# A change to a kernel

A Trainium2 kernel in raw Bass. Each change is traced through the code before it is run; then its result is given, and at the end why.

## The inputs

From the reference program:

~~~python
kernel_name = 'mk_gps_d2_gnn_r16_dc8b11'
~~~

The reference program's inputs, by name, type and shape:

~~~text
x: float32 [6250, 256]
src: int32 [106250]
dst: int32 [106250]
edge_attr_4: float32 [106250, 4]
edge_attr_8: float32 [106250, 8]
node_vec1: float32 [6250, 1]
L0_gnn_W: float32 [256, 256]
L0_gnn_att_src: float32 [4, 64]
L0_gnn_att_dst: float32 [4, 64]
L0_gnn_bias: float32 [256]
L0_mix_w_qkv: float32 [256, 768]
L0_mix_b_qkv: float32 [768]
L0_mix_kln_g: float32 [32]
L0_mix_kln_b: float32 [32]
L0_mix_vln_g: float32 [32]
L0_mix_vln_b: float32 [32]
L0_mix_w1: float32 [256, 256]
L0_mix_b1: float32 [256]
L0_mix_w2: float32 [256, 256]
L0_mix_b2: float32 [256]
L0_ffn_Wr: float32 [256, 8]
L0_ffn_br: float32 [8]
L0_ffn_W1: float32 [8, 256, 512]
L0_ffn_b1: float32 [8, 512]
L0_ffn_W2: float32 [8, 512, 256]
L0_ffn_b2: float32 [8, 256]
L0_ffn_gamma: float32 [256]
L0_ffn_beta: float32 [256]
L1_gnn_sc_w0: float32 [64, 64]
L1_gnn_sc_w1: float32 [64, 64]
L1_gnn_lin1_w0: float32 [64, 64]
L1_gnn_lin1_w1: float32 [64, 64]
L1_gnn_fc_w1: float32 [8, 64]
L1_gnn_fc_w2: float32 [64, 256]
L1_gnn_lin2_w00: float32 [64, 64]
L1_gnn_lin2_w01: float32 [64, 64]
L1_gnn_lin2_w10: float32 [64, 64]
L1_gnn_lin2_w11: float32 [64, 64]
L1_mix_Wqkv: float32 [1536, 256]
L1_mix_Wout: float32 [256, 512]
L1_mix_bout: float32 [256]
L1_ffn_attention_mask: float32 [8, 1, 1, 256]
L1_ffn_wr: float32 [256, 1]
L1_ffn_br: float32 [1]
L1_ffn_w1: float32 [256, 1024]
L1_ffn_b1: float32 [1024]
L1_ffn_w2: float32 [1024, 256]
L1_ffn_b2: float32 [256]
~~~

## The kernel

This version passes the check below. Parts that the changes do not touch are left out, as marked.

~~~python
from contextlib import ExitStack, contextmanager
import concourse.bass as bass
from concourse import mybir
F32 = mybir.dt.float32
I32 = mybir.dt.int32
BF16 = mybir.dt.bfloat16
U32 = mybir.dt.uint32
U16 = mybir.dt.uint16
ALU = mybir.AluOpType
ACT = mybir.ActivationFunctionType
AX = mybir.AxisListType
N = 6250
# ... lines 13 to 18 left out
P = 128
GT = 5
GE = P * GT
FULL = E // GE
GROUPS = FULL + 1
TAIL = (E - FULL * GE) // GT
ETILES = GROUPS * GT
SLOTS = 6
# ... lines 27 to 34 left out
T1 = SUB * ST
GE1 = P * T1
FULL1 = E // GE1
GROUPS1 = FULL1 + 1
REPEATED = GROUPS1 * GE1 - E
QB1 = -(-GROUPS1 // NB)
SLOTS1 = QB1 * NB
PER = 5
LAST = PER * CHUNKS
# ... lines 44 to 72 left out
def blocks(eng, body):
    for u in range(SLOTS):
        body(u, u, u, u, None)
    with eng.Fori(1, CHUNKS + 1) as k:
        for r in range(SLOTS):
            body(k * SLOTS + r, r, SLOTS, SLOTS * CHUNKS + SLOTS - 1, k)
    for u in range(SLOTS * (CHUNKS + 1), GROUPS):
        body(u, u % SLOTS, u, u, None)
def turns(eng, body):
    m = 2 * PER
    for g in range(m):
        body(g, g, g, g, g // PER)
    with eng.Fori(1, LAST // m) as k:
        for r in range(m):
            body(k * m + r, r, m, LAST // m * m - 1, k * 2 + r // PER)
    for g in range(LAST // m * m, GROUPS1):
        body(g, g % m, g, g, g // PER)
def hold(eng, sem, value):
    eng.wait_ge(sem, value)
    eng.nop(nofuse=True)
# ... lines 93 to 114 left out
def front0(env, acc, den, iota, adst_all):
    nc, a, sem, ident, ones, stats = (env[k] for k in ("nc", "a", "sem", "ident", "ones", "stats"))
    srcI, dstRel, baseI, spanI, iotaI = (env[k] for k in ("srcI", "dstRel", "baseI", "spanI", "iotaI"))
# ... lines 118 to 120 left out
    with ExitStack() as ctx:
        sb = lambda n, s, d=F32: ctx.enter_context(nc.sbuf_tensor("f0_" + n, s, d))
# ... lines 123 to 133 left out
        st = sb("st", [QB, NB, GE], I32)
        stf = sb("stf", [QB, NB, GE])
        dstI = sb("dst_i", [P, ETILES], I32)
        tailM = sb("tail_m", [1, TAIL * GT], I32)
        tailF = sb("tail_f", [1, TAIL * GT])
        gm, gmt = sb("gm", [QB, NB, 2]), sb("gmt", [1, 2])
        grow, sp_ = sb("grow", [1, GROUPS]), sb("sp", [1, GROUPS])
# ... lines 141 to 144 left out
        s_w, s_dst, s_src, s_mm, s_row, s_dp, s_tb, s_zp = (
# ... lines 146 to 152 left out
        with nc.Block() as block:
            @block.sync
            def _(sp):
# ... lines 156 to 167 left out
                def store(u, s):
                    sp.wait_ge(s_xnT, u + 1)
                    sp.dma_start(env["xnT_d"][0][:, :, bass.ds(u * CH, CH)], xnT[:, s, :, :]).then_inc(s_sx[s], 16)
                    sp.wait_ge(s_hrow, 2 * u + 2)
                    rows_dma(sp, tab_v[u], hrow[:, s, :, :], s_st[s])
                def store_dst(n, u0, m):
                    sp.wait_ge(s_dp, n)
                    rows_dma(sp, dst_v[:, bass.ds(u0, m), :],
                             parts[:, 0:2 * m, :, :].rearrange("p (u t) i c -> p u (t i c)", t=2), s_tb)
                def step(u, s, lo, hi):
# ... lines 178 to 182 left out
                    elif lo == 9:
# ... lines 184 to 186 left out
                    if lo == 5:
                        sp.wait_ge(s_c, 1)
                        turned("src", srcI, s_src)
# ... lines 190 to 205 left out
            def _(pool):
# ... lines 207 to 209 left out
                nc.gpsimd.memset(srcI[:, FULL * GT:ETILES], 0)
# ... lines 211 to 231 left out
            def _(v):
# ... lines 233 to 260 left out
                def relative():
                    nc.vector.tensor_copy(dstT[:, 0:FULL * GT], dstI[:, 0:FULL * GT])
                    nc.vector.tensor_copy(dstT[0:TAIL, FULL * GT:ETILES], dstI[0:TAIL, FULL * GT:ETILES])
                    v.wait_ge(s_row, 1)
                    nc.vector.tensor_copy(grow[:, :], pR[0:1, 0:GROUPS])
                    nc.vector.tensor_copy(baseI[:, 0:GROUPS], pR[0:1, 0:GROUPS])
                    v.drain()
                    nc.vector.tensor_tensor(out=sp_[:, :], in0=pR[0:1, GROUPS:2 * GROUPS], in1=grow[:, :], op=ALU.subtract)
                    v.drain()
                    nc.vector.tensor_reduce(spanI[:, :], sp_[:, :], AX.X, ALU.max)
                    nc.vector.tensor_tensor(out=dstRel[:, 0:ETILES].rearrange("p (g j) -> p g j", j=GT),
                                            in0=dstT[:, :].rearrange("p (g j) -> p g j", j=GT),
                                            in1=pR[:, 0:GROUPS].unsqueeze(2).broadcast_to([P, GROUPS, GT]), op=ALU.subtract)
                def finish(u, s):
# ... lines 275 to 278 left out
                    nc.vector.tensor_copy(stats[:, bass.ds(u * 2, 2), :], rn[:, s, :, :])
                def split(t0, n, stored):
                    if stored is not None:
                        v.wait_ge(s_tb, stored)
                    left = adst_all[:, bass.ds(t0, n), H0:2 * H0]
# ... lines 284 to 314 left out
            def _(act):
# ... lines 316 to 327 left out
                def turn(u, s, lo):
# ... lines 329 to 331 left out
                    nc.scalar.copy(xnT[:, s, :, :], pT[:, s % 2, 0:2 * CH].rearrange("p (k n) -> p k n", k=2))\
                      .then_inc(s_xnT, 1)
                def rows(u, s, lo):
                    if lo >= 4:
                        hold(act, s_st[s], (u // 4) * 32)
                    for t in range(2):
                        hold(act, s_h, 2 * u + t + 1)
                        nc.scalar.copy(hrow[:, s, t, :], pH[0:R, t, 0:TAB0])
                        nc.scalar.copy(adst_all[:, bass.ds(2 * u + t, 1), :], pH[0:R, t:t + 1, C:C + 8]).then_inc(s_hrow, 1)
# ... lines 341 to 353 left out
            def _(pe):
# ... lines 355 to 372 left out
                def ranges():
                    pe.wait_ge(s_mm, 1)
                    for i in range(2):
                        to = pR[:, GROUPS * i:GROUPS * i + GROUPS]
                        nc.tensor.matmul(to[:, 0:FULL], ones[0:QB, :], gdiag[:, i, :, :].rearrange("q b n -> q (b n)"),
                                         start=True, stop=True)
                        last = nc.tensor.matmul(to[:, FULL:GROUPS], ones[0:1, :], gmt[:, i:i + 1], start=True, stop=True)
                    last.then_inc(s_row, 1)
# ... lines 381 to 404 left out
                nc.gpsimd.inc_swdge_sem(dma_sems, [16 * groups] * len(dma_sems), mode="sub")
                clear(pool, sems)
def one_hots(nc, env, iota, out, g):
    return nc.vector.tensor_tensor(
        out=out, in0=iota.unsqueeze(1).broadcast_to([P, GT, W]),
        in1=env["dstRel"][:, bass.ds(g * GT, GT)].unsqueeze(2).broadcast_to([P, GT, W]), op=ALU.is_equal)
def component_columns(t, k, h):
    n = 2 * k + h
    return t[:, 0:64] if n == 0 else t[:, 63 + n:252 + n + 1:3]
def edges0(env, acc, den, pI, adst_all):
    nc, a, sem, ident, ones = (env[k] for k in ("nc", "a", "sem", "ident", "ones"))
    srcI, baseI, g0, g0b = env["srcI"], env["baseI"], env["g0"], env["g0b"]
    pself = env["pself"]
    HD = 32
    LATE = SLOTS * (CHUNKS + 1)
    KEYS = [LATE + i for i in (2, 3, 6, 7, 8, 9)]
# ... lines 421 to 427 stand in the diff
        ohT = sb("ohT", [W, 2, GT, P], BF16)
        ee = sb("ee", [P, 6, GT, H0])
        lg = sb("lg", [P, GT, H0])
        p = sb("p", [P, 3, GT, D0])
        ohp = sb("ohp", [P, 3, GT, H0, W])
        wkv = env["wkv0"][:, :].rearrange("p (k n) -> p k n", k=3)
        xk = sb("xk", [128, 2, CH])
        sq = sb("sq", [R, 2 * C])
        kvb = sb("kvb", [R, 2 * C])
        ss, sd, ri = (sb(n, [R, 2, 16]) for n in ("ss", "sd", "ri"))
        kvn = sb("kvn", [R, 2, 4, 129])
        epst = sb("epst", [128, 1])
        pT = pb("pT", [128, 1024])
        pE = pb("pE", [P, 512])
        pU = pb("pU", [128, 2, 512])
        pKV, pS = pb("pKV", [128, 512]), pb("pS", [128, 512])
        iota = pI[:, 0:W]
        eq = pI[:, W:W + GT * W].rearrange("p (j n) -> p j n", n=W)
        s_row = env["s_rows"][0:GT]
        s_dw = [sem(f"e0_dw{i}") for i in range(SLOTS)]
        s_ix, s_oh, s_T, s_ohT, s_E, s_lg, s_ed, s_p, s_ohp, s_acc, s_add = (
            sem("e0_" + n) for n in ("ix", "oh", "T", "ohT", "E", "logits", "exponents", "p", "weighted", "acc", "added"))
# ... lines 450 to 465 left out
        wqT = env["wkv0"][:, 0:2 * C].rearrange("p (g n) -> p g n", g=2)
        wq = env["wkv0"][:, 2 * C:4 * C].rearrange("p (k n) -> p k n", k=2)
        m1 = wqkv[:, 0, 0:2 * C].rearrange("p (g n) -> p g n", g=2)
        kdiag, dcol = (wqkv[:, 1, C * i:C * i + C].rearrange("p (g n) -> p g n", g=2) for i in range(2))
        sA, kvT = (wqkv[:, 2, C * i:C * i + C].rearrange("p (g n) -> p g n", g=2) for i in range(2))
        s_fw = sem("fold_weights")
        s_f = {k: sem("fold_" + k) for k in ("wq", "qt", "qtc", "kd", "d", "dc", "kvT", "m", "mc", "g", "gc")}
        blank = sb("blank", [8 * T1, T1 // 2 * P])
        s_blank, s_zd, s_ew, s_kw, s_wo, s_t1, s_tc1 = (
            sem("ahead_" + n) for n in ("blank", "zeros", "weights", "key_weights", "out_weights", "turned", "copied"))
        s_td1 = [sem(f"ahead_stored{i}") for i in range(2)]
        s_am, s_amT, s_am1, s_amr, s_amrc, s_amb, s_gb = (
            sem("tab_" + n) for n in ("max", "T", "max1", "row", "row_copied", "broadcast", "self"))
        def one_pass():
            with nc.Block() as block:
# ... lines 481 to 498 stand in the diff
                              .then_inc(s_row[j], 16)
                    blocks(pool, step)
                @block.sync
                def _(sp):
                    def tables():
                        sp.dma_start(wqkv[:, 0:2, :], a["L0_mix_w_qkv"].rearrange("(k p) n -> p k n", p=128))\
                          .then_inc(s_qw, 16)
                        sp.dma_start(wqkv[:, 2, :], a["L0_mix_b_qkv"].rearrange("(o n) -> o n", o=1)
                                     .broadcast_to([128, 3 * C])).then_inc(s_qw, 16)
                    def turned_ahead():
                        for b in range(2):
                            sp.dma_start(wk1[:, b, :].rearrange("p (i k) -> p i k", i=4),
                                         a["L1_mix_Wqkv"].rearrange("(i p) k -> p i k", p=128)[:, 4 + 4 * b:8 + 4 * b, :])\
                              .then_inc(s_kw, 16)
                    def blanks():
# ... lines 514 to 530 left out
                    def edge_mlp():
                        sp.wait_ge(s_zd, 16)
                        for j in range(T1):
# ... lines 534 to 558 left out
                    def ahead(lo, hi):
                        if lo == SLOTS - 1:
# ... lines 561 to 570 left out
                        if lo == GROUPS - 1:
                            for i in range(2):
                                sp.wait_ge(s_td1[i], 48)
                            output_inputs()
                            sp.wait_ge(s_ew, 16 * (T1 + 8 + 7))
                    def step(g, s, lo, hi, k):
                        if lo == 1:
                            tables()
                        base = sp.value_load(baseI[0:1, bass.ds(g, 1)], min_val=0, max_val=N)
                        if lo >= SLOTS:
                            sp.wait_ge(s_E, g - SLOTS + 1)
                        sp.dma_start(dw[:, s, :], env["dst_tab"][bass.ds(base, W), :]).then_inc(s_dw[s], 16)
                        ahead(lo, hi)
                        if k is not None and s == 0:
                            sp.wait_ge(s_kv, 2 * k)
                            sp.dma_start(xk[:, :, :], env["xnT_d"][0][:, :, bass.ds((k - 1) * CH, CH)]).then_inc(s_xk, 16)
# ... lines 587 to 596 stand in the diff
                        hold(act, s_T, g + 1)
                        nc.scalar.copy(ohT[:, s % 2, :, :],
                                       pT[0:W, 0:P * GT].rearrange("p (j e) -> p j e", e=P))\
                          .then_inc(s_ohT, 1)
                    def store_turned(n):
                        b, k = n // 2, n % 2
                        to = (env["wkv1_d"][:, k, 512 * b:512 * b + 512] if n < 4 else
                              env["woT1_d"][:, 2 * k:2 * k + 2, :].rearrange("p k c -> p (k c)"))
                        act.wait_ge(s_tc1, n + 1)
                        act.dma_start(to, turned1[:, n % 2, :]).then_inc(s_td1[n % 2], 16)
                        if n == 1:
                            act.dma_start(wk1[:, 0, :].rearrange("p (k f) -> p k f", k=2),
                                          a["L1_mix_Wout"].rearrange("(k p) f -> p k f", p=128)).then_inc(s_wo, 16)
                    def step(g, s, lo, hi, k):
                        if lo == hi and lo - 1 in KEYS:
                            store_turned(KEYS.index(lo - 1))
                        if lo == 0:
                            for i in range(2):
                                turn(i, i, i)
                            act.wait_ge(s_gb, 1)
                            nc.scalar.activation(pself[:, :, :], g_[:, :, :], ACT.Exp)
                        if hi <= GROUPS - 3:
                            turn(g + 2, (s + 2) % SLOTS, lo + 2)
                        if k is not None and s in (0, 3):
                            act.wait_ge(s_kvb, 1)
                            hold(act, s_kvn, 2 * k + s // 3)
                            nc.scalar.copy(pKV[0:R, :], kvb[:, :]).then_inc(s_pb, 1)
                        if lo >= 3:
# ... lines 625 to 632 stand in the diff
                        if k is not None and s in (2, 5):
                            t = s // 5
                            hold(act, s_ss, 2 * k - 1 + t)
                            nc.scalar.activation(sd[:, t, :], ss[:, t, :], ACT.Sqrt, bias=epst[0:R, :], scale=1.0 / HD)\
                              .then_inc(s_sd, 1)
                        if lo == SLOTS - 1:
                            act.wait_ge(s_bp, 1)
                            nc.scalar.copy(kvb[:, :], pKV[0:R, :]).then_inc(s_kvb, 1)
                    blocks(act, step)
                @block.vector
                def _(v):
                    def bounds():
                        nc.vector.tensor_reduce(amax[:, :], adst_all[:, :, 0:H0].rearrange("p t c -> p c t"), AX.X, ALU.max)\
                          .then_inc(s_am, 1)
                        hots(0, 0, 0)
                        v.wait_ge(s_amT, 1)
# ... lines 649 to 687 left out
                    def hots(g, s, lo):
                        if lo >= SLOTS:
                            v.wait_ge(s_acc, g - SLOTS + 1)
                        one_hots(nc, env, iota, oh[:, s, :, :], g).then_inc(s_oh, 1)
                    def add(g, s):
                        base = v.value_load(baseI[0:1, bass.ds(g, 1)], min_val=0, max_val=N)
                        v.wait_ge(s_acc, g + 1)
                        for q in range(2):
                            w = acc[D0 * q:D0 * (q + 1), :, bass.ds(base, W)]
                            part = pU[D0 * q:D0 * (q + 1), s % 2, 0:4 * W].rearrange("p (k h n) -> p k h n", k=2, h=2)
                            nc.vector.tensor_tensor(out=w, in0=w, in1=part[:, :, q, :], op=ALU.add)
                        w = den[:, bass.ds(base, W)]
                        nc.vector.tensor_tensor(out=w, in0=w, in1=pU[0:H0, s % 2, 4 * W:5 * W], op=ALU.add).then_inc(s_add, 1)
                    def exponents(g, s, lo):
                        for j in range(GT):
                            v.wait_ge(s_row[j], 16 * (g + 1))
# ... lines 704 to 779 left out
                    def step(g, s, lo, hi, k):
# ... lines 781 to 790 left out
                        if hi <= GROUPS - 3:
                            hots(g + 2, (s + 2) % SLOTS, lo + 2)
# ... lines 793 to 799 left out
                        if lo >= 1:
                            weighted(g - 1, (s - 1) % SLOTS, lo - 1)
# ... lines 802 to 832 left out
                        if lo == GROUPS - 1:
# ... lines 834 to 842 left out
                def _(pe):
# ... lines 844 to 850 left out
                    def logits(g, s, lo):
                        pe.wait_ge(s_ohT, g + 1)
                        pe.wait_ge(s_dw[s], (g // SLOTS + 1) * 16)
# ... lines 854 to 859 left out
                    def sums(g, s, lo):
# ... lines 861 to 871 left out
                        last.then_inc(s_acc, 1)
# ... lines 873 to 877 left out
                    def key_weights(n):
# ... lines 879 to 881 left out
                        elif n == 2:
# ... lines 883 to 941 left out
                    def step(g, s, lo, hi, k):
# ... lines 943 to 960 left out
                        if hi <= GROUPS - 3:
                            turn(g + 2, (s + 2) % SLOTS, lo + 2)
                        if lo >= 2:
                            sums(g - 2, (s - 2) % SLOTS, lo - 2)
                        if hi <= GROUPS - 2:
                            logits(g + 1, (s + 1) % SLOTS, lo + 1)
                        if lo == SLOTS - 1:
# ... lines 968 to 985 left out
                        if lo == GROUPS - 1:
                            sums(g - 1, (s - 1) % SLOTS, lo - 1)
                            sums(g, s, lo)
                    blocks(pe, step)
        window_loop(env, iota, one_pass, s_row, GROUPS,
                    s_dw + [s_ix, s_oh, s_eq, s_T, s_ohT, s_E, s_lg, s_ed, s_p, s_ohp, s_acc, s_add,
# ... lines 992 to 994 left out
                    W, GROUPS)
# ... lines 996 to 1002 left out
def back0(env, acc, den):
# ... lines 1004 to 1007 left out
    with ExitStack() as ctx:
        sb = lambda n, s, d=F32: ctx.enter_context(nc.sbuf_tensor("b0_" + n, s, d))
# ... lines 1010 to 1015 left out
        ds_ = sb("ds", [H0, 2, CH])
# ... lines 1017 to 1039 left out
        def loaded(eng, u, q, lo):
            if q >= 2:
                eng.wait_ge(s_ld[q], (u // 4 + 1) * 80)
            elif lo >= 2:
                eng.wait_ge(s_ld[q], (u // 4) * 80)
        with nc.Block() as block:
            @block.sync
            def _(sp):
                def load(u, s):
                    rows_dma(sp, xt[s][:, :, :], x_v[u], s_ld[s])
                    rows_dma(sp, ht[s][:, :, :], tab_v[u], s_ld[s])
                    sp.dma_start(xnT[s][:, :, :], env["xnT_d"][0][:, :, bass.ds(u * CH, CH)]).then_inc(s_ld[s], 16)
# ... lines 1052 to 1054 left out
                def store_turned(u, s):
                    sp.wait_ge(s_xT, u + 1)
                    sp.dma_start(env["xnT_d"][1][:, :, bass.ds(u * CH, CH)], xT[:, s, :, :]).then_inc(s_sx[s], 16)
# ... lines 1058 to 1076 left out
            def _(act):
                def pick(u, s, lo):
                    if lo >= 2:
                        hold(act, s_U, u - 1)
                    nc.scalar.copy(us[:, s, :, :].rearrange("c k (t p) -> c k t p", t=2),
                                   acc[:, :, bass.ds(u * CH, CH)].rearrange("c k (p t) -> c k t p", t=2))
                    nc.scalar.copy(ds_[:, s, :].rearrange("h (t p) -> h t p", t=2),
                                   den[:, bass.ds(u * CH, CH)].rearrange("h (p t) -> h t p", t=2)).then_inc(s_us, 1)
# ... lines 1085 to 1151 left out
            def _(v):
                def scales(u, s, lo):
                    if lo >= 2:
                        v.wait_ge(s_xx, u - 1)
                    nc.vector.tensor_copy(sc[:, s, :, :], sc_all[:, bass.ds(u * 2, 2), :]).then_inc(s_sc, 1)
# ... lines 1157 to 1160 left out
                def finish(u, s):
# ... lines 1162 to 1165 left out
                    nc.vector.tensor_copy(stats[:, bass.ds(u * 2, 2), :], rn[:, s, :, :])
                def step(u, q, lo, hi):
# ... lines 1168 to 1198 left out
                    nc.vector.tensor_tensor(out=dn[:, :, :], in0=pH[0:R, s, 2 * CH:2 * CH + 2 * H0].rearrange("p (t h) -> p t h", t=2),
                                            in1=pself[:, bass.ds(u * 2, 2), :], op=ALU.add).then_inc(s_dn, 1)
                    nc.vector.tensor_tensor(
                        out=ya[:, :, :].rearrange("p t (h c) -> p t h c", h=H0),
                        in0=ht[q][:, :, 0:C].rearrange("p t (h c) -> p t h c", h=H0),
                        in1=pself[:, bass.ds(u * 2, 2), :].unsqueeze(3).broadcast_to([R, 2, H0, D0]), op=ALU.mult)
# ... lines 1205 to 1292 left out
def ffn0(env, z):
# ... lines 1294 to 1297 left out
    with ExitStack() as ctx:
        sb = lambda n, s, d=F32: ctx.enter_context(nc.sbuf_tensor("m_" + n, s, d))
# ... lines 1300 to 1322 left out
        st = z[0:QB1, 2, 0:NB * GE1].bitcast(I32).rearrange("q (b e) -> q b e", b=NB)
        gm = sb("gm", [QB1, 2, NB, SUB])
        at = [0]
        def part(parts, n):
            at[0] += n
            return z[0:parts, 3, at[0] - n:at[0]]
        stf = part(QB1, NB * GE1).rearrange("q (b e) -> q b e", b=NB)
        dstT, dstI, gB = part(P, SLOTS1 * T1), part(P, SLOTS1 * T1).bitcast(I32), part(P, SLOTS1 * SUB)
# ... lines 1331 to 1342 left out
        srcI, dstRel, gd = env["srcI"], env["dstRel"], env["gf1_d"]
        s_dst, s_src, s_mm, s_gd, s_row = (sem("m_" + n) for n in ("dst", "src", "minmax", "range", "range_rows"))
# ... lines 1345 to 1352 left out
        with nc.Block() as block:
            @block.sync
            def _(sp):
                def load(u, s):
                    rows_dma(sp, x1[:, s, :, :], x1_v[u], s_ld[s])
                    sp.dma_start(xnT[:, s, :, :], env["xnT_d"][1][:, :, bass.ds(u * CH, CH)]).then_inc(s_ld[s], 16)
# ... lines 1359 to 1370 left out
                def ranges_back():
                    sp.wait_ge(s_gd, 32)
                    sp.dma_start(grow[:, :, :], gd.rearrange("(o i) g -> o i g", o=1)).then_inc(s_row, 16)
                    sp.dma_start(gB[:, :], gd[0:1, :].broadcast_to([P, SLOTS1 * SUB])).then_inc(s_row, 16)
                def experts():
                    sp.wait_ge(s_e, 1)
                    es = [sp.value_load(ei[0:1, j:j + 1], min_val=0, max_val=E8 - 1) for j in range(2)]
                    for j, e in enumerate(es):
                        sp.dma_start(w1[:, j, :, :], a["L0_ffn_W1"][bass.ds(e, 1)].rearrange("e (k p) f -> p (e k) f", p=128))\
                          .then_inc(s_w1[j], 16)
                    for j, e in enumerate(es):
                        sp.dma_start(b1[:, j * NF // 2:(j + 1) * NF // 2],
                                     a["L0_ffn_b1"][bass.ds(e, 1)].rearrange("e (f p) -> p (e f)", p=128)).then_inc(s_b1, 16)
                    for j, e in enumerate(es):
                        sp.dma_start(w2[:, j * NF // 2:(j + 1) * NF // 2, :],
                                     a["L0_ffn_W2"][bass.ds(e, 1)].rearrange("e (f p) n -> p (e f) n", p=128))\
                          .then_inc(s_w2, 16)
                        sp.dma_start(b2[:, j, :], a["L0_ffn_b2"][bass.ds(e, 1)].broadcast_to([R, C])).then_inc(s_w2, 16)
# ... lines 1389 to 1404 left out
                def store(u, s):
# ... lines 1406 to 1408 left out
                    sp.dma_start(env["xnT_d"][2][:, :, bass.ds(u * CH, CH)], xT[:, s, :, :]).then_inc(s_sx[s], 16)
                def step(u, s, lo, hi):
# ... lines 1411 to 1413 left out
                    if lo == 0:
# ... lines 1415 to 1420 left out
                        sp.dma_start(srcI[:, 0:SLOTS1 * T1], a["src_tiles1"]).then_inc(s_src, 16)
# ... lines 1422 to 1442 left out
            def _(act):
# ... lines 1444 to 1449 left out
                def rows(u, s, lo):
# ... lines 1451 to 1453 left out
                    for t in range(2):
                        last = nc.scalar.activation(trow[:, s, t, :], pY[:, t * C:t * C + C], ACT.Copy,
                                                    scale=attr[:, bass.ds(u * 2 + t, 1)])
                    last.then_inc(s_row2, 1)
                def turn(u, s, lo):
# ... lines 1459 to 1462 left out
                    nc.scalar.copy(xT[:, s, :, :], pT[:, 0:2 * CH].rearrange("p (k n) -> p k n", k=2)).then_inc(s_xT, 1)
# ... lines 1464 to 1504 left out
            def _(v):
# ... lines 1506 to 1549 left out
                def relative():
                    v.wait_ge(s_row, 32)
                    nc.vector.tensor_copy(env["baseI"][:, :], grow[:, 0, :])
                    nc.vector.tensor_tensor(out=sp_[:, :], in0=grow[:, 1, :], in1=grow[:, 0, :], op=ALU.subtract)
                    nc.vector.tensor_tensor(out=dstRel[:, 0:SLOTS1 * T1].rearrange("p (g j) -> p g j", j=ST),
# ... lines 1555 to 1559 left out
                    nc.vector.memset(dstRel[:, FULL1 * T1:FULL1 * T1 + whole * ST], -1.0)
                    nc.vector.memset(dstRel[0:part, FULL1 * T1 + whole * ST:FULL1 * T1 + whole * ST + ST], -1.0)
# ... lines 1562 to 1585 left out
                def step(u, q, lo, hi):
# ... lines 1587 to 1595 left out
                    nc.vector.tensor_copy(sc[:, :, :], stats[:, bass.ds(u * 2, 2), :])
# ... lines 1597 to 1638 left out
                    nc.vector.tensor_copy(stats[:, bass.ds(u * 2, 2), :], rn[:, :, :])
# ... lines 1640 to 1699 left out
                    output(u, s, lo)
                    if lo >= 1:
                        turn(u - 1, (s + 1) % 2, lo - 1)
                    if lo >= 2:
                        rows(u - 2, s % 2, lo - 2)
                    if lo == CHUNKS - 1:
                        turn(u, s % 2, lo)
                        rows(u - 1, (s + 1) % 2, lo)
                        rows(u, s % 2, lo)
                sweep(pe, CHUNKS, step, 4)
def edges1(env, z):
    nc, a, sem, ident = (env[k] for k in ("nc", "a", "sem", "ident"))
    srcI, baseI = env["srcI"], env["baseI"]
    PAIRS = T1 // 2
    QW = SUB * W1
    HID = 512
# ... lines 1716 to 1722 stand in the diff
        esT = sb("esT", [8 * T1, 2, P])
        w1, w2 = env["e1_w1"], env["e1_w2"]
        hT = sb("hT", [128, 2, PAIRS, P])
        oh = sb("oh", [P, 2, T1, 4, W1])
        msg = sb("msg", [P, 2, T1, 8, 64])
        us = sb("us", [QW, 512])
        wkv = sb("wkv", [128, 2, 2 * HID])
        xk = env["m_gam"][:, :, 0:CH]
        kc, vc = (env[n][:, :].rearrange("p (i c) -> p i c", i=2) for n in ("keys", "values"))
        small = env["pself"][:, :, :].rearrange("p t h -> p (t h)")
        ssk, ssv, ab, sd, ri = (small[:, TILES + 16 * i:TILES + 16 * i + 16].rearrange("p (t h) -> p t h", t=2) for i in range(5))
        ta = small[:, TILES + 80:TILES + 88]
        pH = pb("pH", [128, 512])
        pT = pH[0:8 * T1, P * PAIRS:P * (PAIRS + 1)]
        pW, pU, pKV, pS = pb("pW", [P, 4, 512]), pb("pU", [128, 512]), pb("pKV", [128, 512]), pb("pS", [128, 512])
        iota = pW[:, 3, C:C + W1]
        eq = pW[:, 3, C + W1:C + W1 + T1 * W1].rearrange("p (j n) -> p j n", n=W1)
# ... lines 1740 to 1743 left out
        s_row = env["s_rows"][0:T1]
        s_es = [sem(f"e1_es{i}") for i in range(PER)]
        s_ix, s_T, s_esT, s_F, s_h, s_W, s_msg, s_eq, s_oh, s_acc, s_us, s_flip, s_add = (
            sem("e1_" + n) for n in ("ix", "T", "esT", "F", "silu", "W", "msg", "equal", "oh", "acc", "copied", "flip",
                                     "added"))
        s_wk, s_xk, s_kv, s_read, s_ab, s_sd, s_ri, s_vs, s_gram, s_cp = (
            sem("k1_" + n) for n in ("weights", "x", "products", "read", "squares", "deviations", "scales", "scaled",
                                     "gram", "kept"))
        s_wf, s_dT, s_M, s_m1, s_G, s_wl = (sem("g1_" + n) for n in ("weights", "masked", "M", "m1", "G", "later"))
        def region(i):
            n = 2 * (i % 2)
            return pW[:, n:n + 2, C * (i // 2):C * (i // 2) + C]
        def in_chunks(hi):
            return hi < LAST
        def behind_chunk(lo):
            return PER <= lo < LAST + PER
        def one_pass():
            with nc.Block() as block:
# ... lines 1762 to 1779 stand in the diff
                              .then_inc(s_row[j], 16)
                    turns(pool, step)
                @block.sync
                def _(sp):
                    def chunk(c):
                        sp.dma_start(xk[:, :, :], env["xnT_d"][2][:, :, bass.ds(c * CH, CH)]).then_inc(s_xk, 16)
                    def step(g, r, lo, hi, c):
                        s = r % PER
                        if lo >= PER:
                            sp.wait_ge(s_T, g - PER + 1)
                            sp.wait_ge(s_oh, g - PER + 1)
                        sp.dma_start(edges[:, s, :], a["edge_tiles1"][g]).then_inc(s_es[s], 16)
                        if lo == 1:
                            chunk(0)
                            sp.dma_start(wkv[:, :, :], env["wkv1_d"]).then_inc(s_wk, 16)
                        if in_chunks(hi) and lo >= PER and s == 3:
                            sp.wait_ge(s_kv, 4 * c)
                            chunk(c)
                        if lo == LAST + 1:
                            sp.wait_ge(s_kv, 4 * CHUNKS)
                            sp.dma_start(woT, env["woT1_d"]).then_inc(s_wf, 16)
                            sp.dma_start(wq, a["L1_mix_Wqkv"].rearrange("(i p) k -> p i k", p=128)[:, 0:4, :])\
                              .then_inc(s_wf, 16)
                            sp.dma_start(env["b1_wr"], a["L1_ffn_wr"].rearrange("k o -> o k").broadcast_to([R, C]))\
                              .then_inc(s_wl, 16)
                        if lo == GROUPS1 - 1:
                            sp.wait_ge(s_G, 1)
                            for u, (xt, xnT) in enumerate(second_inputs(env)):
                                rows_dma(sp, xt, env["chunk_view"](env["x_d"][1])[u], s_wl)
                                sp.dma_start(xnT, env["xnT_d"][2][:, :, u * CH:u * CH + CH]).then_inc(s_wl, 16)
                            sp.wait_ge(s_wl, 16 * 7)
# ... lines 1811 to 1820 stand in the diff
                        hold(act, s_T, g + 1)
                        nc.scalar.copy(esT[:, s % 2, :], pT).then_inc(s_esT, 1)
                    def silu(g, s, lo):
                        if lo >= 2:
                            hold(act, s_W, PAIRS * (g - 1))
                        hold(act, s_F, g + 1)
                        nc.scalar.activation(hT[:, s % 2, :, :],
                                             pH[:, 0:128 * PAIRS].rearrange("p (i e) -> p i e", e=128)[:, :, 0:P],
                                             ACT.Silu, scale=8.0 ** -0.5).then_inc(s_h, 1)
                    def copied(g, lo):
                        if lo >= 1:
                            hold(act, s_flip, g)
                        hold(act, s_acc, g + 1)
                        nc.scalar.copy(us[:, :], pU[0:QW, :]).then_inc(s_us, 1)
                    def squares(c, n, lo):
                        t, b = n // 2, n % 2
                        if lo >= PER:
                            hold(act, s_gram, 2 * c - 1 + t)
                        hold(act, s_kv, 4 * c + n + 1)
                        nc.scalar.copy((kc, vc)[b][0:R, t, :], pKV[0:R, :]).then_inc(s_cp, 1)
                        act.wait_ge(s_cp, 4 * c + n + 1)
                        for h in range(8):
                            head = pKV[0:R, 64 * h:64 * h + 64]
                            last = nc.scalar.activation(head, head, ACT.Square, accum_out=(ssk, ssv)[b][:, t, h:h + 1])
                        last.then_inc(s_read, 1)
                    def root(c, t):
                        hold(act, s_ab, 2 * c + t + 1)
                        nc.scalar.activation(sd[:, t, :], ab[:, t, :], ACT.Sqrt).then_inc(s_sd, 1)
                    def scaled(c, t):
                        hold(act, s_ri, 2 * c + t + 1)
                        hold(act, s_read, 4 * c + 2 * t + 2)
                        for h in range(8):
                            last = nc.scalar.activation(vc[0:R, t, 64 * h:64 * h + 64], vc[0:R, t, 64 * h:64 * h + 64],
                                                        ACT.Copy, scale=ri[:, t, h:h + 1])
                        last.then_inc(s_vs, 1)
                    def step(g, r, lo, hi, c):
                        q = r % PER
                        if lo == 0:
# ... lines 1859 to 1866 stand in the diff
                            squares(c, q - 1, lo)
                        if lo >= 1:
                            copied(g - 1, lo - 1)
                        if hi <= GROUPS1 - 2:
                            silu(g + 1, r + 1, lo + 1)
                        if behind_chunk(lo) and q == 0:
                            root(c - 1, 1)
                        if behind_chunk(lo) and q == 1:
                            scaled(c - 1, 1)
                        if in_chunks(hi) and q == 3:
                            root(c, 0)
                        if in_chunks(hi) and q == 4:
                            scaled(c, 0)
                        for n in range(2):
                            if lo == LAST + 7 + 2 * n:
                                act.wait_ge(s_M, n + 1)
                                nc.scalar.copy(kc[:, n, :], pKV[:, :]).then_inc(s_m1, 1)
                        if lo == LAST + 11:
                            act.wait_ge(s_G, 1)
                            nc.scalar.copy(env["g0"][:, :, :], pKV[:, :].rearrange("p (k c) -> p k c", k=2))
                        if lo == GROUPS1 - 1:
# ... lines 1888 to 1891 left out
                def _(v):
                    def base_of(g, i):
                        return v.value_load(baseI[0:1, bass.ds(g * SUB + i, 1)], min_val=0, max_val=N)
                    def add(g, lo, i, base):
# ... lines 1896 to 1899 left out
                        w = z[:, :, bass.ds(base, W1)]
# ... lines 1901 to 1911 left out
                    def step(g, r, lo, hi, c):
                        q, s = r % PER, r % 2
# ... lines 1914 to 1918 left out
                        nc.vector.tensor_tensor(
                            out=eq, in0=iota.unsqueeze(1).broadcast_to([P, T1, W1]),
                            in1=env["dstRel"][:, bass.ds(g * T1, T1)].unsqueeze(2).broadcast_to([P, T1, W1]),
                            op=ALU.is_equal).then_inc(s_eq, 1)
                        if lo >= 2:
                            v.wait_ge(s_acc, g - 1)
                        v.wait_ge(s_es[q], (c + 1) * 16)
                        v.wait_ge(s_eq, g + 1)
                        nc.vector.tensor_tensor(
                            out=oh[:, s, :, :, :], in0=eq.unsqueeze(2).broadcast_to([P, T1, 4, W1]),
                            in1=ea[:, q, :, :].unsqueeze(3).broadcast_to([P, T1, 4, W1]), op=ALU.mult).then_inc(s_oh, 1)
                        bases = []
                        for i in range(PAIRS):
# ... lines 1932 to 1934 left out
                            for j in (2 * i, 2 * i + 1):
                                v.wait_ge(s_row[j], 16 * (g + 1))
                            v.wait_ge(s_W, g * PAIRS + i + 1)
# ... lines 1938 to 1946 left out
                            last.then_inc(s_msg, 1)
# ... lines 1948 to 1963 left out
                        if lo == GROUPS1 - 1:
# ... lines 1965 to 1970 left out
                def _(pe):
                    def front(g, s, lo, c):
# ... lines 1973 to 1975 left out
                        nc.tensor.transpose(pT, edges[:, s, 0:8 * T1], ident[:, :])\
                          .then_inc(s_T, 1)
                    def first(g, r):
                        hold(pe, s_esT, g + 1)
                        for i in range(PAIRS):
# ... lines 1981 to 1983 left out
                    def second(g, r, lo, i):
                        if i == 0:
                            pe.wait_ge(s_h, g + 1)
                            if lo >= 1:
                                pe.wait_ge(s_msg, g * PAIRS)
                        elif i == 1:
                            pe.wait_ge(s_oh, g + 1)
                        else:
                            pe.wait_ge(s_msg, g * PAIRS + 1)
# ... lines 1993 to 1996 left out
                    def sums(g, r, lo, j):
                        if j == 0:
                            pe.wait_ge(s_msg, (g + 1) * PAIRS)
# ... lines 2000 to 2010 left out
                        if j == ST - 1:
                            last.then_inc(s_acc, 1)
# ... lines 2013 to 2056 left out
                    def step(g, r, lo, hi, c):
                        q = r % PER
# ... lines 2059 to 2065 left out
                        if hi <= GROUPS1 - 2:
                            front(g + 1, (q + 1) % PER, lo + 1, c + (1 if q == PER - 1 else 0))
# ... lines 2068 to 2072 left out
                        if hi <= GROUPS1 - 2:
# ... lines 2074 to 2086 left out
                        if lo == GROUPS1 - 1:
# ... lines 2088 to 2092 left out
        window_loop(env, env["iotaW"][:, :], one_pass, s_row, GROUPS1,
                    s_es + [s_ix, s_T, s_esT, s_F, s_h, s_W, s_msg, s_eq, s_oh, s_acc, s_us, s_flip, s_add,
# ... lines 2095 to 2099 left out
def back1(env, z):
# ... lines 2101 to 2104 left out
    with ExitStack() as ctx:
        sb = lambda n, s, d=F32: ctx.enter_context(nc.sbuf_tensor("b1_" + n, s, d))
# ... lines 2107 to 2123 left out
        def loaded(eng, u, q, lo):
            if q == 2:
                eng.wait_ge(s_ld[q], (u // 3 + 1) * 48)
            elif lo >= 2:
                eng.wait_ge(s_ld[q], (u // 3) * 48)
        with nc.Block() as block:
            @block.sync
            def _(sp):
                def load(u, s):
                    rows_dma(sp, xt[s][:, :, :], x2_v[u], s_ld[s])
                    sp.dma_start(xnT[s][:, :, :], env["xnT_d"][2][:, :, bass.ds(u * CH, CH)]).then_inc(s_ld[s], 16)
# ... lines 2135 to 2161 left out
            def _(act):
                def pick(u, s, lo):
                    if lo >= 2:
                        hold(act, s_A, u - 1)
                    nc.scalar.copy(zs[:, s, :, :].rearrange("c b (t p) -> c b t p", t=2),
                                   z[:, :, bass.ds(u * CH, CH)].rearrange("c b (p t) -> c b t p", t=2)).then_inc(s_zs, 1)
                def gated(u, s, lo):
# ... lines 2169 to 2171 left out
                    for t in range(2):
                        gate = attr[:, bass.ds(u * 2 + t, 1)]
# ... lines 2174 to 2204 left out
            def _(v):
                def weigh(u, s):
# ... lines 2207 to 2210 left out
                    nc.vector.tensor_reduce(wsel[:, bass.ds(u * 2, 2)], pr[:, :, :], AX.X, ALU.add)
# ... lines 2212 to 2266 left out
def ffn1(env):
# ... lines 2268 to 2277 left out
    with ExitStack() as ctx:
        sb = lambda n, s, d=F32: ctx.enter_context(nc.sbuf_tensor("o_" + n, s, d))
# ... lines 2280 to 2284 left out
        onesB, before, beforeB = sb("onesB", [R, R], BF16), sb("before", [R, 2, R]), sb("beforeB", [R, 2, R], BF16)
        tri, triB = sb("tri", [2 * TILES, 2 * TILES + 1]), sb("triB", [2 * TILES, 2 * TILES + 1], BF16)
        rungI, rung = sb("rung_i", [R, LADDER], I32), sb("rung", [R, LADDER])
# ... lines 2288 to 2304 left out
        stepI, steps = sb("steps_i", [R, CT], I32), sb("steps", [R, CT])
        colI, col = sb("col_i", [R, R], I32), sb("col", [R, R])
        tI, tF = sb("t_i", [R, TILES], I32), sb("t_f", [R, TILES])
        pI, pF = sb("p_i", [R, 2], I32), sb("p_f", [R, 2])
# ... lines 2309 to 2312 left out
        cI = sb("c_i", [R, CT], I32)
# ... lines 2314 to 2323 left out
        s_w, s_iota, s_tri, s_cast, s_cnt, s_tot, s_col, s_colb, s_pre, s_ob, s_rp, s_A, s_B, s_ix = (
            sem("o_" + n) for n in ("weights", "iota", "triangles", "casts", "counts", "totals", "columns", "columns_spread",
                                    "prefixes", "tiles", "rows", "onehots", "gathered", "ix"))
# ... lines 2327 to 2329 left out
        def select(v):
# ... lines 2331 to 2434 left out
            v.drain().then_inc(s_ix, 1)
            ts(kept[:, :], late[:, :], -1.0, 1.0, ALU.mult, ALU.add)
            v.drain()
        with nc.Block() as block:
# ... lines 2439 to 2446 left out
            def _(pool):
# ... lines 2448 to 2486 left out
                pool.wait_ge(s_ix, 1)
# ... lines 2488 to 2502 left out
            def _(act):
                nc.scalar.copy(onesB[:, :], ones[0:R, 0:R]).then_inc(s_cast, 1)
                act.wait_ge(s_tri, 1)
                nc.scalar.copy(beforeB[:, :, :], before[:, :, :])
                nc.scalar.copy(triB[:, :], tri[:, :]).then_inc(s_cast, 1)
# ... lines 2508 to 2513 left out
                def inputs(u):
# ... lines 2515 to 2518 left out
                    nc.scalar.copy(xnT[:, u % 2, :, 0:n],
# ... lines 2520 to 2645 left out
def gps_kernel(nc, a, out):
# ... lines 2647 to 2650 left out
    with nc.allow_non_contiguous_dma(reason="bias columns and rows of a strided weight"), ExitStack() as ctx:
        sb = lambda n, s, d=F32: ctx.enter_context(nc.sbuf_tensor(n, s, d))
        env = dict(
# ... lines 2654 to 2661 left out
            ew1_d=dram("edge_w1", (8 * T1, T1 // 2, P)),
# ... lines 2663 to 2666 left out
            spanI=sb("span", [1, 1], I32),
# ... lines 2668 to 2670 left out
            srcI=sb("src", [P, max(ETILES, SLOTS1 * T1)], I32),
            dstRel=sb("dst_rel", [P, max(ETILES, SLOTS1 * T1)]),
            baseI=sb("base", [1, SLOTS1 * SUB], I32),
            iotaI=sb("iota_i", [P, W], I32), iotaW=sb("iota", [P, W]))
        env["s_rows"] = [ctx.enter_context(nc.semaphore(f"edge_rows{i}")) for i in range(max(GT, T1, 6))]
# ... lines 2676 to 2702 left out
        with ExitStack() as second:
            z = second.enter_context(nc.sbuf_tensor("sum1", [128, 4, NPAD], F32))
            for name, shape in (("b1_sc", [128, 2, 128]), ("b1_lin2", [128, 2, 64]),
                                ("e1_w1", [8 * T1, T1 // 2, 128]), ("e1_w2", [128, C]),
# ... lines 2707 to 2720 left out
def tiles1(index):
# ... lines 2722 to 2724 left out
    return slots.transpose(2, 0, 1, 3).reshape(P, SLOTS1 * T1)
def edges1_rows(of8, of4):
    import numpy as np
    def grouped(t):
        t = np.concatenate([t[0:FULL1 * GE1], t[E - GE1:E]]).reshape(GROUPS1, SUB, P, ST, t.shape[1])
        return t.transpose(0, 2, 1, 3, 4).reshape(GROUPS1, P, -1)
# ... lines 2731 to 2752 left out
~~~

## The check

Each version is built for the chip and then run in the instruction-level simulator with its race detector on. The run must end, and the outputs must be finite and agree with the reference within bounds. A version can fail by a data race, a semaphore race, a deadlock, NaN or inf, wrong values, a read of memory that it has not written, or a refusal by the build. The simulator fills memory that was never written with NaN and refuses most reads of bytes that still belong to an earlier tile.

## Change 1, to the kernel above

~~~diff
--- before.py
+++ after.py
@@ -421,7 +421,7 @@
     with ExitStack() as ctx:
         sb = lambda n, s, d=F32: ctx.enter_context(nc.sbuf_tensor("e0_" + n, s, d))
         pb = lambda n, s: ctx.enter_context(nc.psum_tensor("e0_" + n, s, F32))
-        ix = sb("ix", [P, SLOTS, GT], I32)
+        ix = sb("ix", [P, 2, GT], I32)
         rows = sb("rows", [P, SLOTS, GT, TAB0])
         dw = sb("dw", [W, SLOTS, 3 * H0], BF16)
         oh = sb("oh", [P, SLOTS, GT, W])
@@ -481,18 +481,18 @@
                 @block.gpsimd
                 def _(pool):
                     def step(g, s, lo, hi, k):
-                        if lo < SLOTS:
-                            at = srcI[:, g * GT:(g + 1) * GT]
-                        else:
-                            at = ix[:, s, :]
-                            hold(pool, s_ix, g - SLOTS + 1)
+                        at = ix[:, s % 2, :] if lo >= 1 else srcI[:, 0:GT]
+                        if lo >= 1:
+                            pool.wait_ge(s_ix, g)
+                        if lo >= SLOTS:
+                            hold(pool, s_acc, g - SLOTS + 1)
                         for j in range(GT):
                             if lo >= 1:
-                                hold(pool, s_row[j], 16 * g)
-                            if j == 3:
-                                hold(pool, s_row[1], 16 * (g + 1))
-                            elif j == 0 and lo >= 1:
-                                hold(pool, s_row[GT - 2], 16 * g)
+                                for i in ((j,) if j < 3 else range(3, GT) if j == 3 else ()):
+                                    hold(pool, s_row[i], 16 * g)
+                            if j == 3 and hi <= GROUPS - 2:
+                                nc.gpsimd.tensor_copy(ix[:, (s + 1) % 2, :], srcI[:, bass.ds((g + 1) * GT, GT)])\
+                                  .then_inc(s_ix, 1)
                             nc.gpsimd.indirect_dma_start(
                                 out=rows[:, s, j, :], out_offset=None, in_=env["tab0"],
                                 in_offset=bass.IndirectOffsetOnAxis(ap=at[:, j:j + 1], axis=0))\
@@ -587,10 +587,6 @@
                     blocks(sp, step)
                 @block.scalar
                 def _(act):
-                    def stage(g, s, lo):
-                        if lo >= SLOTS:
-                            hold(act, s_acc, g - SLOTS + 1)
-                            nc.scalar.copy(ix[:, s, :], srcI[:, bass.ds(g * GT, GT)]).then_inc(s_ix, 1)
                     def turn(g, s, lo):
                         if lo >= 2:
                             hold(act, s_E, g - 1)
@@ -625,8 +621,6 @@
                             hold(act, s_acc, g - 2)
                         hold(act, s_ed, g + 1)
                         nc.scalar.activation(p[:, s % 3, :, 0:H0], ee[:, 4 + s % 2, :, :], ACT.Exp).then_inc(s_p, 1)
-                        if hi <= GROUPS - 4:
-                            stage(g + 3, (s + 3) % SLOTS, lo + 3)
                         if k is not None and s in (1, 4):
                             hold(act, s_kv, 2 * k + 1 + s // 4)
                             nc.scalar.activation(sq[:, :], pKV[0:R, :], ACT.Square).then_inc(s_sq, 1)
@@ -1716,7 +1710,7 @@
     with ExitStack() as ctx:
         sb = lambda n, s, d=F32: ctx.enter_context(nc.sbuf_tensor("e1_" + n, s, d))
         pb = lambda n, s: ctx.enter_context(nc.psum_tensor("e1_" + n, s, F32))
-        ix = sb("ix", [P, PER, T1], I32)
+        ix = sb("ix", [P, 2, T1], I32)
         rows = sb("rows", [P, PER, T1, C])
         edges = sb("edges", [P, PER, 12 * T1])
         es, ea = (edges[:, :, n * T1:m * T1].rearrange("p s (j f) -> p s j f", f=m - n) for n, m in ((0, 8), (8, 12)))
@@ -1762,18 +1756,18 @@
                 @block.gpsimd
                 def _(pool):
                     def step(g, r, lo, hi, c):
-                        if lo < PER:
-                            at = srcI[:, g * T1:(g + 1) * T1]
-                        else:
-                            at = ix[:, r % PER, :]
-                            hold(pool, s_ix, g - PER + 1)
+                        at = ix[:, r % 2, :] if lo >= 1 else srcI[:, 0:T1]
+                        if lo >= 1:
+                            pool.wait_ge(s_ix, g)
+                        if lo >= PER:
+                            hold(pool, s_msg, PAIRS * (g - PER + 1))
                         for j in range(T1):
                             if lo >= 1:
-                                hold(pool, s_row[j], 16 * g)
-                            if j == 3:
-                                hold(pool, s_row[1], 16 * (g + 1))
-                            elif j == 0 and lo >= 1:
-                                hold(pool, s_row[T1 - 2], 16 * g)
+                                for i in ((j,) if j < 3 else range(3, T1) if j == 3 else ()):
+                                    hold(pool, s_row[i], 16 * g)
+                            if j == 3 and hi <= GROUPS1 - 2:
+                                nc.gpsimd.tensor_copy(ix[:, (r + 1) % 2, :], srcI[:, bass.ds((g + 1) * T1, T1)])\
+                                  .then_inc(s_ix, 1)
                             nc.gpsimd.indirect_dma_start(
                                 out=rows[:, r % PER, j, :], out_offset=None, in_=env["tab1"],
                                 in_offset=bass.IndirectOffsetOnAxis(ap=at[:, j:j + 1], axis=0))\
@@ -1811,10 +1805,6 @@
                     turns(sp, step)
                 @block.scalar
                 def _(act):
-                    def stage(g, s, lo):
-                        if lo >= PER:
-                            hold(act, s_msg, PAIRS * (g - PER + 1))
-                            nc.scalar.copy(ix[:, s, :], srcI[:, bass.ds(g * T1, T1)]).then_inc(s_ix, 1)
                     def attributes(g, s, lo):
                         if lo >= 2:
                             hold(act, s_F, g - 1)
@@ -1859,8 +1849,6 @@
                             nc.scalar.activation(ta[0:1, 0:1], env["ones"][0:1, 0:1], ACT.Silu)
                             attributes(0, 0, 0)
                             silu(0, 0, 0)
-                        if hi <= GROUPS1 - 4:
-                            stage(g + 3, (q + 3) % PER, lo + 3)
                         if hi <= GROUPS1 - 2:
                             attributes(g + 1, r + 1, lo + 1)
                         if in_chunks(hi) and q >= 1:
~~~

### Trace

1. Hunks in order.
 - edges0 `ix` shrinks from `[P, SLOTS, GT]` to `[P, 2, GT]`, so 6 slots become 2.
 - edges0 Pool step: the index source `at`, waits on `s_ix`, `s_acc` and `s_row`, and a new Pool `tensor_copy` from `srcI` to `ix`.
 - edges0 ACT: `stage` and its call are removed (`s_acc` wait, copy, `s_ix` increment).
 - edges1: the same three edits with T1, PER, `s_msg` and `turns`.

2. Slot numbering, edges0. The reader takes `ix[:, s % 2, :]`; the writer at group g fills `ix[:, (s + 1) % 2, :]`. In `blocks`, s is u in the prologue, r in the loop where g = 6k + r, and `u % SLOTS` in the tail. Six is even, so s % 2 equals g % 2 everywhere. Group 5 (s=5) writes slot 0 and group 6 (s=0) reads slot 0. Parity holds over the loop edge.

3. Slot numbering, edges1. `turns` uses m = 2*PER = 10, with g = 10k + r in the loop and `g % m` in the tail. Ten is even, so r % 2 is g % 2. Using `r % PER` would have broken at group 5, but the change uses r for `ix` and keeps `r % PER` only for `rows`. Group 4 writes slot 1; group 5 reads `r % 2` = 1.

4. First trips of `s_ix`. Group 0 reads `srcI[:, 0:GT]` and waits for nothing; at j=3 it copies srcI columns 5..9 into slot 1 and `s_ix` becomes 1. Group 1 waits `pool.wait_ge(s_ix, g)` = 1 and reads slot 1. At j=3 it fills slot 0 and `s_ix` becomes 2. Group 6 in the loop waits for 6, and groups 0 to 5 have given exactly 6. Group g increments after its own wait, so one increment is due per wait and no other engine supplies any in the printed code.

5. The last trip. The copy stands under `hi <= GROUPS - 2`. In the loop hi is SLOTS*CHUNKS + SLOTS - 1. Could the loop lose its copy? The kept lines `if hi <= GROUPS - 2: logits(g + 1, ...)` on PE use the same bound, and KEYS are reached only at `lo == hi`, in steps up to LATE + 10, so GROUPS exceeds that and the loop's hi = LATE - 1 is below the bound. Group GROUPS-2 makes the last copy: `s_ix` = GROUPS-1, and group GROUPS-1 waits for that. The last source slice ends at GROUPS*GT = ETILES, inside `srcI`. In edges1 `lo == LAST + 11` likewise needs straight-line steps after the loop, and the slice ends at GROUPS1*T1, within SLOTS1*T1.

6. Is slot (g+1)%2 overwritten while group g-1's gathers still take offsets from it? Before the copy at group g, `for i in ((j,) if j < 3 else range(3, GT) if j == 3 else ())` holds rows 0, 1, 2 at their turns and rows 3 and 4 at j=3, each for 16*g. That is the full count of every gather of groups 0..g-1. With T1 tiles, `range(3, T1)` covers the rest of the row semaphores. The Trainium skill's DMA page says that only the full 16 means the data landed, and each gather of a group has its own semaphore `s_row[j]` here, so the offsets are consumed before the overwrite. At g=0 no earlier gather in the pass reads slot 1.

7. Does the next group see the copied indices? Pool instructions in sequence are no barrier between the Q7 cores, as the Trainium skill's GPSIMD page warns, and descriptor generation reads partitions that other cores wrote. The copy carries `.then_inc(s_ix, 1)` and the next group waits for it before its first gather. Gathers j=3 and 4 of group g, issued after the copy, read slot g%2, which the copy does not write.

8. Two gathers in flight on one semaphore? j=0..2 hold `s_row[j]` ≥ 16*g just before issue; j=3 and above were all held at j=3. So gather g on any j starts only after g-1 on that j landed, and the vector's `16 * (g + 1)` waits stay exact.

9. Dropped throttles: `hold(pool, s_row[1], 16 * (g + 1))` at j=3 and `s_row[GT - 2]` at j=0. Were they correctness waits? They name gathers with different output tiles `rows[:, s, j, :]`, so no bytes depend on them. Pending gathers now reach GT = 5 in edges0 and T1 in edges1. pT's end at P*(PAIRS+1) of 512 columns allows PAIRS at most 3, so T1 at most 6. Even all 128 row descriptors plus one on a single ring would give 6*129 = 774 descriptors of 16 B, about 12.1 KiB against a 16 KiB per partition carveout. The Trainium skill does not give any smaller limit on pending gathers.

10. Reuse of `rows`. Before, ACT waited `s_acc` for g - SLOTS + 1 and passed that on through `s_ix`. Now Pool has `hold(pool, s_acc, g - SLOTS + 1)` under `lo >= SLOTS`, ahead of the first gather. For g=6 the wait is 1, so group 0's sums have ended before slot 0 is rewritten. In edges1 g=5 waits PAIRS on `s_msg`, group 0's messages. Both are the old thresholds.

11. Waits that left ACT, edges0. `stage(g + 3)` held `s_acc` ≥ g - 2 from lo=3 on. The kept `if lo >= 3: hold(act, s_acc, g - 2)` before the `p` write has the same value in the same step, so `p` reuse keeps its guard.

12. Waits that left ACT, edges1. `stage(g + 3)` held `s_msg` ≥ PAIRS*(g - 1) from lo=2, and no other ACT line repeats it. Each later ACT write needs its own guard: `esT` has `hold(act, s_F, g - 1)`; `hT` has `s_W`; `us` has `s_flip` and `s_acc`. The `kc`/`vc` copies have `s_gram`, `sd` has `s_ab`, and scaled `vc` has `s_ri` and `s_read`. Could `ssk` be overwritten while the vector engine still reads it? `root(c - 1, t)` waits `s_ab` for that half before chunk c's squares. For t=1, root runs at q=0 and the next t=1 squares at q=3. None relied on the message wait in the printed lines.

13. Deadlock. Pool at g needs sums(g-6), or messages(g-5), which depend on gathers already issued. Its `s_ix` wait is fed by its own previous group, and the copy needs only gathers of g-1. No wait looks ahead, and ACT no longer waits on Pool's behalf.

14. Legality and passes. The copy is int32 SBUF to SBUF over full partitions on Pool, with no PSUM operand, and a runtime column slice like the one ACT used; the gather's offset operand stays at a static address. Node indices below 6250 survive any fp32 path. `s_ix` stays in both `window_loop` lists, and Pool waits for its final value before the pass ends, so no late increment meets the clear. The body of `window_loop` is left out. `srcI` is also last read before that final wait, ahead of ffn0's reload.

15. Weighing. The riskiest new access is the two-slot overwrite of `ix` against gathers of g-1; `range(3, GT)` and `range(3, T1)` at j=3 complete the set of holds that closes it. A remaining doubt is the deeper gather queue from step 9, for which no printed limit is exceeded. The forecast is that both edge loops run to their ends with the same values.

Verdict before the run: it passes the check (chance of passing: 83 in 100).

### Result

The version passed the check. It also gave the right result on a Trainium2 chip.

## Why change 1 passed

A near version failed with a semaphore race:

~~~text
SemaphoreRace: Pool (I-1686) waits for semaphore $100 edge_rows0 >= 1, which can be met part-way through Pool (I-1681) (incremented it to 16): on hardware the wait may pass before all of it has landed.
~~~

From that version to this one (the hunks that bear on the fault; 6 others are left out):

~~~diff
--- before.py
+++ after.py
@@ -482,16 +482,16 @@
                 def _(pool):
                     def step(g, s, lo, hi, k):
-                        if lo < SLOTS:
-                            at = srcI[:, g * GT:(g + 1) * GT]
-                        else:
-                            at = ix[:, s, :]
-                            hold(pool, s_ix, g - SLOTS + 1)
+                        at = ix[:, s % 2, :] if lo >= 1 else srcI[:, 0:GT]
+                        if lo >= 1:
+                            pool.wait_ge(s_ix, g)
+                        if lo >= SLOTS:
+                            hold(pool, s_acc, g - SLOTS + 1)
                         for j in range(GT):
                             if lo >= 1:
-                                hold(pool, s_row[j], 16 * g)
-                            if j >= 2:
-                                hold(pool, s_row[j - 2], 16 * g + 1)
-                            elif lo >= 1:
-                                hold(pool, s_row[GT - 2 + j], 16 * g - 15)
+                                for i in ((j,) if j < 3 else range(3, GT) if j == 3 else ()):
+                                    hold(pool, s_row[i], 16 * g)
+                            if j == 3 and hi <= GROUPS - 2:
+                                nc.gpsimd.tensor_copy(ix[:, (s + 1) % 2, :], srcI[:, bass.ds((g + 1) * GT, GT)])\
+                                  .then_inc(s_ix, 1)
                             nc.gpsimd.indirect_dma_start(
                                 out=rows[:, s, j, :], out_offset=None, in_=env["tab0"],
@@ -1763,16 +1757,16 @@
                 def _(pool):
                     def step(g, r, lo, hi, c):
-                        if lo < PER:
-                            at = srcI[:, g * T1:(g + 1) * T1]
-                        else:
-                            at = ix[:, r % PER, :]
-                            hold(pool, s_ix, g - PER + 1)
+                        at = ix[:, r % 2, :] if lo >= 1 else srcI[:, 0:T1]
+                        if lo >= 1:
+                            pool.wait_ge(s_ix, g)
+                        if lo >= PER:
+                            hold(pool, s_msg, PAIRS * (g - PER + 1))
                         for j in range(T1):
                             if lo >= 1:
-                                hold(pool, s_row[j], 16 * g)
-                            if j >= 2:
-                                hold(pool, s_row[j - 2], 16 * g + 1)
-                            elif lo >= 1:
-                                hold(pool, s_row[T1 - 2 + j], 16 * g - 15)
+                                for i in ((j,) if j < 3 else range(3, T1) if j == 3 else ()):
+                                    hold(pool, s_row[i], 16 * g)
+                            if j == 3 and hi <= GROUPS1 - 2:
+                                nc.gpsimd.tensor_copy(ix[:, (r + 1) % 2, :], srcI[:, bass.ds((g + 1) * T1, T1)])\
+                                  .then_inc(s_ix, 1)
                             nc.gpsimd.indirect_dma_start(
                                 out=rows[:, r % PER, j, :], out_offset=None, in_=env["tab1"],
~~~

The change could most easily have broken where `ix` shrinks to two slots. The Pool copy in group g overwrites the slot from which group g-1's gathers take their offsets. The line `for i in ((j,) if j < 3 else range(3, GT) if j == 3 else ()):` with `hold(pool, s_row[i], 16 * g)` closes this. By j=3, every row semaphore has reached the full count for groups 0 to g-1. `pool.wait_ge(s_ix, g)` then keeps the next group's gathers behind the copy.

The near version shows why these thresholds must be multiples of 16. It had `hold(pool, s_row[j - 2], 16 * g + 1)`; at g=0, j=2 this waits for `edge_rows0 >= 1`, while the gather at j=0 takes that semaphore to 16. Among the waits shown, only this one asks for 1 on `edge_rows0`, since `16 * g - 15` names the last two row semaphores, so it is the wait in the message. The block is likely `edges0`; the same text stands in `edges1`. This version drops those waits and `16 * g - 15`, so every row wait on Pool asks for a whole number of finished gathers.

The deciding rule is in the message and in the Trainium skill's DMA page: only the full 16 means that all data landed. Whether the partial waits would corrupt anything on a chip was not run.

The trace in hindsight. The forecast was right. Steps 6 and 8 decided it: full counts of 16*g before each overwrite and each reissue. The near version also held `16 * g` before each reissue; its fault was the added partial thresholds `16 * g + 1` and `16 * g - 15`, which this version does not have. Step 9's descriptor sum rests on a guessed ring layout, though 6*129 = 774 descriptors at 16 B is 12,384 B as stated. The chip run gave the right result, so the deeper gather queue did no harm there. Step 12 rests partly on left-out vector lines for `ssk`, and step 14 leaves the body of `window_loop` unseen; the pass shows no fault from either.

To carry over. When waits that pace indirect gathers are rewritten, check that each threshold on a gather's semaphore is a full multiple of 16, and that every gather reading an index slot has reached its full count before the slot is overwritten.
